# A change to a kernel

A Trainium2 kernel in raw Bass. Each change is traced through the code before it is run; then its result is given, and at the end why.

## The inputs

From the reference program:

~~~python
kernel_name = 'mk_vit_tower_d1_tok_img4096_r4_70a930'
~~~

The reference program's inputs, by name, type and shape:

~~~text
x: float32 [16, 128, 64, 2]
L0_tok_log_dt: float32 [128]
L0_tok_B: float32 [128, 64, 2]
L0_tok_inv_A_real: float32 [128, 64]
L0_tok_A_imag: float32 [128, 64]
L0_attn_Wq: float32 [1024, 1024]
L0_attn_bq: float32 [1024]
L0_attn_Wk: float32 [1024, 1024]
L0_attn_bk: float32 [1024]
L0_attn_Wv: float32 [1024, 1024]
L0_attn_bv: float32 [1024]
L0_attn_Wo: float32 [1024, 1024]
L0_attn_bo: float32 [1024]
L0_ffn_gate_q: int32 [2752, 1024]
L0_ffn_gate_scale: float32 [2752]
L0_ffn_gate_A: float32 [1024, 32]
L0_ffn_gate_B: float32 [32, 2752]
L0_ffn_up_q: int32 [2752, 1024]
L0_ffn_up_scale: float32 [2752]
L0_ffn_up_A: float32 [1024, 32]
L0_ffn_up_B: float32 [32, 2752]
L0_ffn_down_q: int32 [1024, 2752]
L0_ffn_down_scale: float32 [1024]
L0_ffn_down_A: float32 [2752, 32]
L0_ffn_down_B: float32 [32, 1024]
~~~

## The kernel

This version passes the check below. Parts that the changes do not touch are left out, as marked.

~~~python
import math
from contextlib import ExitStack
import concourse.bass as bass
from concourse import mybir
F32 = mybir.dt.float32
F32R = mybir.dt.float32r
F16 = mybir.dt.float16
BF16 = mybir.dt.bfloat16
I32 = mybir.dt.int32
ALU = mybir.AluOpType
ACT = mybir.ActivationFunctionType
X = mybir.AxisListType.X
P = 128
C, H, N = 16, 128, 64
D = 1024
# ... lines 16 to 31 left out
class Chain:
# ... lines 33 to 36 left out
    def end(self, turns, n, first):
        assert self.count - first == n, (self.count - first, n)
        self.count, self.turn = first + turns * n, 0
# ... lines 40 to 47 left out
    def after(self, ins):
        self.mark(ins)
        self.wait()
# ... lines 51 to 57 left out
def ssm_and_norm(nc, ssm, cr, ci, h0_dram, xn_hi, xn_lo, ident, w_first, wv_first, b_first, first, rooms):
    sems = []
    with ExitStack() as st:
# ... lines 61 to 72 left out
        half = [sb(f"half{k}", [P, 1]) for k in range(7)]
# ... lines 74 to 76 left out
        a1, a2, at = (sb(n, [P, H, TI]) for n in ("a1", "a2", "a_tmp"))
# ... lines 78 to 112 left out
        def _(sp):
# ... lines 114 to 127 left out
        def _(pool):
# ... lines 129 to 192 left out
        def _(pe):
# ... lines 194 to 231 left out
        def _(act):
# ... lines 233 to 303 left out
        def _(dve):
# ... lines 305 to 307 left out
            for k, (above, below) in enumerate(((-1.0, 1.0), (-TWO_PI, TWO_PI), (TWO_PI, -TWO_PI), (math.pi / 2, 0.0),
                                                (0.0, math.pi / 2), (math.pi / 2, math.pi / 2), (1.0, -1.0))):
                nc.vector.memset(half[k][0:N, :], above).then_inc(s_const, 1)
                nc.vector.memset(half[k][N:P, :], below).then_inc(s_const, 1)
# ... lines 312 to 351 left out
            def rotations(k, part):
# ... lines 353 to 360 left out
                if part == 2:
                    tt(a1[:, hs, :], a1[:, hs, :], at[:, hs, :], ALU.add).then_inc(s_a, 1)
# ... lines 363 to 388 left out
            def power(u):
                dve.wait_ge(s_v1, u + 1)
                tt(v[u % 2], v[u % 2], v_second[:], ALU.add).then_inc(s_v, 1)
# ... lines 392 to 428 left out
CH = 512
NCH = TOK // CH
BPC = CH // H
# ... lines 432 to 442 left out
I = 2752
IT = -(-I // P)
FULL = I // P
REST = I - FULL * P
HB = FULL * 2 * P + P
Q_ZERO, Q_STEP, LR_SCALE = 7.5, 0.005, 0.02
# ... lines 449 to 458 stand in the diff
        self.value, self.ends, count = {}, [], 0
        for g, kind in enumerate(KINDS):
            for name in {"half": half, "whole": whole, "seven": seven}[kind]:
# ... lines 462 to 467 left out
    def end(self, g):
        return self.ends[g]
PROD = Events(("a", "b"), ("gate_a", "up_a", "gate_b", "up_b"), ("p1", "p6", "p5", "p2", "p7", "p3", "p4"))
READ = Events(("gate_a", "up_a", "gate_b", "up_b"), ("gate_a", "up_a", "gate_b", "up_b"),
              ("w1", "v", "w3", "x5", "w2", "gate_a", "x7", "gate_b", "up_a"))
LOWS = Events(("a", "b"), ("gate_a", "up_a", "gate_b", "up_b"), ("gate_a", "gate_b", "up_b", "up_a"))
TERM = Events(("a", "b"), ("gate_a", "up_a", "gate_b", "up_b"), ("gate_a",))
SNAP = Events((), (), ("gate", "up"))
class Rooms:
    def __init__(self, nc):
        self.nc, self.base = nc, -(-nc.sbuf_base // 32) * 32
        at, self.start = self.base, {}
        for name, size in (("x_hi", 32768), ("x_lo", 32768), ("w", 16384), ("wv", 16384), ("raw_v", 8192), ("raw", 8192),
                           ("v2", 16384), ("v1", 16384), ("bob", 4096), ("v0", 16384), ("prob", 16384), ("probt", 8192),
                           ("qk", 4096), ("ot", 4096), ("extra", 8192), ("small", 3936)):
            self.start[name] = at
            at += size
        self.end = at
        assert at <= nc.sbuf_usable_end, at
    def put(self, name, shape, dt, room, skip=0):
        return self.nc.alloc_sbuf_tensor_at(name, shape, dt, offset=self.start[room] + skip)
    def filler(self, room, until, skip=0):
        at, end = self.start[room] + skip, self.start[until] if until else self.end
# ... lines 491 to 550 left out
def power_of_two(chain, low, scale, top, least=1e-20):
# ... lines 552 to 558 left out
def layer(nc, t, out, first, rooms, small, xn_hi, xn_lo, ident, mask, h0_dram):
    def put(name, shape, dt, room, skip=0):
        return rooms.put(name, shape, dt, room, skip)
# ... lines 562 to 573 left out
    ot = [put(f"ot{s}", [P, BPC, 2, H], F16, "ot", 2048 * s) for s in two]
# ... lines 575 to 582 left out
    woh, wol = put("wo_hi", [P, KT, D], F16, "v0"), put("wo_lo", [P, KT, D], F16, "v2")
# ... lines 584 to 586 left out
    res = [put(f"residual{s}", [P, D], F32, "raw", 4096 * s) for s in two]
    bob = put("bo_rows", [P, D], F32, "bob")
    stats, mv, std, eps = (small("d_" + n, s) for n, s in (("stats", [P, 2, 6]), ("mv", [P, 2]), ("std", [P, 2]), ("eps", [P, 1])))
    x2_hi, x2_lo = xn_hi, xn_lo
    lowh, lowl = (put("low_" + n, [P, VPAIRS, H], F16, "extra", at) for n, at in (("hi", 0), ("lo", 2048)))
    ast = put("gu_a", [P, 2, KT, 2 * R], F16, "extra", 4096)
    araw = put("gu_a_raw", [P, KT, 2 * R], F32, "extra", 6144)
# ... lines 594 to 597 left out
    b_raw = put("gu_b_raw", [P, I], F32, "probt")
    lst = put("low_stack", [P, 2, TOK], F16, "prob")
    gs, us = ([[put(f"{n}{s}{c}", [P, CH], F32, ("prob", "probt")[s], (8192, 0)[s] + at + 2048 * c) for c in two] for s in two]
              for n, at in (("gate", 0), ("up", 4096)))
    first_g, first_u = (put(f"first_{n}", [P, CH], F32, "qk", 2048 * m) for m, n in enumerate(("gate", "up")))
    bst = put("gu_b_stack", [P, 2, I], F16, "v1")
    a_d = put("down_a", [P, IT, 2 * R], F16, "v1", 4 * I)
    scl = small("gu_scale", [P, 2, IT])
    ad_raw = put("down_a_raw", [P, IT, R], F32, "ot")
    qraw = put("q_raw", [P, 2, D], I32, "w")
    q16 = [put(f"q_f16{s}", [P, 2, D], F16, "w", 8192 + 4096 * s) for s in two]
    qsum = [put(f"q_sums{s}", [P, 4, KH * P], F16, "v0", 8192 + 4096 * s) for s in two]
    hid = [put(f"hidden{s}", [P, BPP, 2, H], F16, "v0", 4096 * s) for s in two]
# ... lines 611 to 618 stand in the diff
    bd_raw = put("down_b_raw", [P, D], F32, "ot")
    bd = [put(f"down_b{k}", [P, D], F32R, "wv", 16384 + 4096 * k) for k in two]
    inner = [put("inner_stack0", [P, TOK // 2], F32R, "bob"), put("inner_stack1", [P, TOK // 2], F32R, "prob")]
    parts = [put("hid_parts0", [P, HB], F16, "ot"), put("hid_parts1", [P, HB], F16, "w"), put("hid_parts2", [P, HB], F16, "v0")]
# ... lines 623 to 626 left out
    with ExitStack() as st:
        ps_p = [st.enter_context(nc.psum_tensor(f"ps_p{s}", [P, CH], F32)) for s in two]
        ps_s, ps_t, ps_o = (st.enter_context(nc.psum_tensor(n, s, F32)) for n, s in (
            ("ps_s", [P, HPT, CH]), ("ps_t", [P, CH]), ("ps_o", [P, CH])))
    with ExitStack() as st:
        acc = [st.enter_context(nc.psum_tensor(f"acc{s}", [P, 2, CH], F32)) for s in two]
        pn = st.enter_context(nc.psum_tensor("pn", [P, KT, P], F32))
        ps_i = [st.enter_context(nc.psum_tensor(f"ps_i{s}", [P, CH], F32)) for s in two]
    with ExitStack() as st:
        st.enter_context(nc.psum_tensor("acc_room", [P, 4, CH], F32))
        ps_l = st.enter_context(nc.psum_tensor("ps_l", [P, 2, CH], F32))
# ... lines 638 to 642 left out
    s_od, s_pool = [sem(f"c_od{s}") for s in two], sem("c_pool")
# ... lines 644 to 647 left out
    s_bob, s_res, s_acc, s_h1, s_mv, s_std, s_nrm, s_trn, s_xhi, s_xlo, s_lr, s_lowh, s_lowl = (
        sem("d_" + n) for n in ("bob", "res", "acc", "h1", "mv", "std", "nrm", "trn", "xhi", "xlo", "lr", "lowh", "lowl"))
    s_araw, s_norm, s_ups, s_ahi, s_alo, s_braw, s_bhi, s_blo, s_scl, s_scaled, s_adraw, s_adhi, s_adlo = (
# ... lines 651 to 653 left out
    s_prod, s_low, s_term, s_first, s_read, s_silu, s_hid, s_hhi, s_hlo, s_inner = (
        sem("g_" + n) for n in ("prod", "low", "term", "first", "read", "silu", "hid", "hhi", "hlo", "inner"))
    s_e1, s_e2, s_e3, s_e4 = (sem(f"g_sum{n}") for n in (1, 2, 3, 4))
    s_t1h, s_t2h, s_t3h, s_t4h, s_t1l, s_t2l, s_t3l, s_t4l = (sem(f"g_t{n}{part}") for part in ("hi", "lo") for n in (1, 2, 3, 4))
# ... lines 658 to 672 left out
    def chunk(p, c):
        return slice((2 * p + c) * CH, (2 * p + c + 1) * CH)
    def hid_at(g, c):
        return hid[g % 2][:, c * BPC:(c + 1) * BPC, 0, :], hid[g % 2][:, c * BPC:(c + 1) * BPC, 1, :]
# ... lines 677 to 683 stand in the diff
    def _(sp):
        def load(j):
            sp.wait_ge(s_wlo, 2 * j)
# ... lines 687 to 696 left out
        def store(t):
            j, c = t // NCH, t % NCH
            sp.wait_ge(s_ol, t + 1)
            sp.dma_start(o_dram[c * BPC:(c + 1) * BPC, :, j * 2 * H:(j + 1) * 2 * H].rearrange("n p f -> p n f"),
                         ot[t % 2][:].rearrange("p n a t -> p n (a t)")).then_inc(s_od[t % 2], 16)
        def load_job(q):
            if q == 0:
                sp.wait_ge(first.s_lo_v, 2 * VGROUPS)
                sp.dma_start(raw_v[0:2 * R, 0:D], t["gu_at"]).then_inc(s_job, 16)
                sp.dma_start(raw_v[:, D:D + IT * R], t["down_a"].rearrange("p i r -> p (i r)")).then_inc(s_job, 16)
                return
            sp.wait_ge(s_stat, q)
            if q == 1:
                sp.wait_ge(s_square, 1)
                sp.dma_start(raw_v[:, 0:IT * 2 * R], t["gu_bt"]).then_inc(s_job, 16)
                sp.dma_start(raw_v[:, IT * 2 * R:IT * 2 * (R + 1)], t["gu_scale"].rearrange("p m i -> p (m i)")).then_inc(s_job, 16)
# ... lines 713 to 726 left out
        def load_output(n):
            at = (KT - 1) * NCH + n // BPC
            sp.wait_ge(s_od[at % 2], 16 * (at // 2 + 1))
            if n >= 3:
                sp.wait_ge(s_acc, n - 2)
# ... lines 732 to 740 left out
        sp.dma_start(bob[:], t["b_o"]).then_inc(s_bob, 16)
# ... lines 742 to 790 left out
        for n in range(C):
# ... lines 792 to 799 left out
            if n == 7:
                sp.wait_ge(s_blo, 2)
# ... lines 802 to 805 left out
        def load_parts(n):
            sp.dma_start(parts[n % 3][:], hid_dram[n, :, :]).then_inc(s_parts[n % 3], 16)
        def load_levels(i):
# ... lines 809 to 814 stand in the diff
                sp.dma_start(qraw[:], t["gu_q"][JOBS[g + 2][0], :, :, :]).then_inc(s_qraw, 16)
            if g == SECOND:
                sp.wait_ge(s_prod, PROD.end(SECOND - 1))
# ... lines 818 to 826 stand in the diff
                for k in two:
                    sp.wait_ge(s_out[k], 16 * (SECOND // 2 + (1 - k) * (SECOND % 2)))
                load_parts(0)
            sp.wait_ge(s_hlo, 2 * g + 2)
            rows = slice(p * BPP, (p + 1) * BPP)
            if i < FULL:
# ... lines 833 to 838 left out
        sp.wait_ge(s_prod, PROD.total)
# ... lines 840 to 843 left out
        sp.wait_ge(s_inner, NJ)
        for k in two:
            sp.wait_ge(s_out[k], 16 * (NJ // 2))
# ... lines 847 to 856 left out
        for b in two:
            sp.wait_ge(s_y, C + b)
            sp.dma_start(out[C - 1, :, b * CH:(b + 1) * CH], y[(C - 1) % 2][:, b * CH:(b + 1) * CH]).then_inc(s_yout[(C - 1) % 2], 16)
# ... lines 860 to 862 left out
    def _(pool):
        def residual(n):
            pool.wait_ge(s_h0[n % 2], 16 * (n // 2 + 1))
            nc.gpsimd.tensor_tensor(res[n % 2][:], res[n % 2][:], bob[:], ALU.add).then_inc(s_res, 1)
        for s in range(STEPS):
            if s == STEPS - 1:
                pool.wait_ge(s_bob, 16)
                residual(0)
            for p in two:
                pool.wait_ge(s_max[p], s + 1)
                nc.gpsimd.tensor_tensor(prob[s % 2][p][:], prob[s % 2][p][:], bc(mx[p][:], H, 2), ALU.subtract).then_inc(s_sub[p], 1)
            if s == STEPS - 1:
                residual(1)
# ... lines 876 to 906 stand in the diff
            pool.wait_ge(s_q, g + 1)
            pool.wait_ge(s_prod, PROD.end(g - 2))
            chain.after(tt(sum1, up1, up2, ALU.add))
            chain.after(tt(sum2, sum1, gate1, ALU.subtract))
            chain.mark(tt(sum3, gate1, up1, ALU.subtract))
            tt(sum4, gate2, sum2, ALU.subtract).then_inc(s_qsum, 1)
        def low_hidden(g, c):
            pool.wait_ge(s_hhi, 2 * g + 2 - c)
            hi, lo = hid_at(g, c)
            tt(lo, us[g % 2][c][:].rearrange("p (n t) -> p n t", t=H), hi, ALU.subtract).then_inc(s_hlo, 1)
# ... lines 917 to 935 stand in the diff
                p, k = sum_at(g)
                if (g - SEVENS) % 4 == 0:
                    sum_one(p, k)
                    sum_three(p, k)
                if (g - SEVENS) % 4 == 2:
# ... lines 941 to 950 stand in the diff
            pool.wait_ge(s_h1d[n % 2], 16 * (n // 2 + 1))
            pool.wait_ge(s_lrt, n + 1)
            nc.gpsimd.tensor_tensor(lrt[n % 2][:], lrt[n % 2][:], h1d[n % 2][:], ALU.add).then_inc(s_sum, 1)
    @block.tensor
    def _(pe):
        def products(t, m, start, end):
            n, j, c = place(t, m), t // NCH, t % NCH
            tok = slice(c * CH, (c + 1) * CH)
            out = ps_p[n % 2]
            for k in range(start, end):
# ... lines 961 to 964 left out
            if end == KT:
# ... lines 966 to 1053 left out
        def output(n, b, start, end):
# ... lines 1055 to 1069 left out
            if b == 1 and end == KT:
                last.then_inc(s_acc, 1)
        def to_features(n):
            pe.wait_ge(s_nrm, n + 1)
            if n:
                pe.wait_ge(s_xlo, n)
# ... lines 1076 to 1080 left out
        def low_rank(v):
# ... lines 1082 to 1088 left out
            pe.wait_ge(s_xlo, 2 * v + 2)
# ... lines 1090 to 1129 left out
        for g, kind in enumerate(KINDS):
# ... lines 1131 to 1133 left out
            elif kind == "whole":
                reads.update({k: READ(g, n) for k, n in enumerate(("gate_a", "up_a", "gate_b", "up_b"))})
            else:
                reads.update({0: READ(g, "gate_a"), 2: READ(g, "gate_b"), 1 + 2 * (g % 2): READ(g, "up_a")})
        def free(g, bank):
            if bank in last_read[g]:
                pe.wait_ge(s_read, last_read[g][bank])
        def all_features(g, m, bank, p, c):
            free(g, bank)
            for k in range(KT):
                lev = q16[g % 2][:, m, k * P:(k + 1) * P]
                nc.tensor.matmul(banks[bank], lev, x2_hi[:, k, chunk(p, c)], start=(k == 0), stop=False)
                last = nc.tensor.matmul(banks[bank], lev, x2_lo[:, k, chunk(p, c)], start=False, stop=(k == KT - 1))
            last.then_inc(s_prod, 1)
        def half_features(bank, lev, hi, lo, adds):
# ... lines 1149 to 1153 left out
            last.then_inc(s_prod, 1)
        def low(g, m, c, bank):
            i, p = JOBS[g]
            nc.tensor.matmul(ps_l[:, bank, :], bst[:, m, i * P:(i + 1) * P], lst[:, m, chunk(p, c)], start=True, stop=True).then_inc(s_low, 1)
        def low_half(g, c):
            p = JOBS[g][1]
            for m in two:
                last = nc.tensor.matmul(ps_l[REST * m:REST * m + REST, c, :], bst[:, m, FULL * P:I], lst[:, m, chunk(p, c)], start=True, stop=True)
# ... lines 1162 to 1168 stand in the diff
                pe.wait_ge(s_adlo, 1)
            count = 2 if i < FULL else 1
            for part in range(count):
                for c in two:
                    last = nc.tensor.matmul(ps_i[p][64 * c:64 * c + 64, :], a_d[:, i, :], hid[g % 2][:, c * BPC:(c + 1) * BPC, part, :],
                                            start=(first_one and part == 0), stop=(last_one and part == count - 1))
            last.then_inc(s_inner, 1)
# ... lines 1176 to 1182 left out
        pe.wait_ge(s_blo, 4)
        pe.wait_ge(s_xlo, C)
# ... lines 1185 to 1188 left out
        pe.wait_ge(s_lst[1], 16 * 16)
        pe.wait_ge(s_term, TERM(0, "gate_a"))
        low(0, 0, 1, 0)
# ... lines 1192 to 1198 stand in the diff
            low(g, 0, 0, 0)
            all_features(g, 1, 1, 0, 0)
            pe.wait_ge(s_term, TERM(g - 1, "up_b"))
            low(g, 1, 0, 1)
# ... lines 1203 to 1223 stand in the diff
            a, b, side = chunk(p, 0), chunk(p, 1), 1 + 2 * (g % 2)
            q, sums, fresh = q16[g % 2], qsum[g % 2], g in (SEVENS, SECOND)
            one, two_ = slice(0, KH), slice(KH, KT)
            left, right = slice(0, KH * P), slice(KH * P, D)
            pe.wait_ge(s_q, g + 1)
            if g == SEVENS:
                pe.wait_ge(s_term, TERM(g - 1, "b"))
            else:
                pe.wait_ge(s_read, READ(g - 1, "w2"))
            low(g, 0, 0, 0)
# ... lines 1234 to 1239 stand in the diff
            free(g, side)
            half_features(side, sums[:, 1, :], x2_hi[:, one, b], x2_lo[:, one, b], False)
            pe.wait_ge(s_term, TERM(g, "gate_a"))
            low(g, 1, 1, 0)
            if fresh:
                pe.wait_ge(s_t1l, KH * (p + 1))
            free(g, 2)
            half_features(2, sums[:, 0, :], t1[p][0], t1[p][1], False)
            pe.wait_ge(s_first, SNAP(g, "up"))
            half_features(0, q[:, 0, right], x2_hi[:, two_, a], x2_lo[:, two_, a], True)
            pe.wait_ge(s_read, READ(g, "w1"))
            low(g, 1, 0, 1)
            if fresh:
                pe.wait_ge(s_t3l, KH * (p + 1))
            pe.wait_ge(s_read, READ(g, "v"))
# ... lines 1255 to 1261 stand in the diff
            half_features(side, q[:, 1, right], t4[p][0], t4[p][1], True)
        def down(n, start, end, halves=two):
            if start == 0 and halves[0] == 0:
                if n == 0:
                    pe.wait_ge(s_lev, IT)
                    pe.wait_ge(s_parts[0], 16)
                    pe.wait_ge(s_read, READ(NJ - 1, "gate_a"))
                else:
                    pe.wait_ge(s_parts[n % 3], 16 * (n // 3 + 1))
                    if n == 1:
                        pe.wait_ge(s_read, READ.total)
                    else:
                        pe.wait_ge(s_y1, n - 1)
            for i in range(start, end):
                for part in two if i < FULL else (0,):
                    at = slice((2 * i + part) * P, (2 * i + part + 1) * P)
                    for b in halves:
                        last = nc.tensor.matmul(acc[n % 2][:, b, :], parts[n % 3][:, at], levels[i][:, b * CH:(b + 1) * CH],
                                                start=(i == 0 and part == 0), stop=(i == FULL))
            return last
        def low_term(n):
            if n == 0:
                pe.wait_ge(s_bd, 1)
                pe.wait_ge(s_read, READ.total)
            else:
                pe.wait_ge(s_lrt, n)
            pe.wait_ge(s_ist, n // BPC + 1)
            for b in two:
# ... lines 1290 to 1295 stand in the diff
        down(0, 16, IT).then_inc(s_main, 1)
        for n in range(1, C - 1):
            down(n, 0, IT // 2)
            low_term(n)
            down(n, IT // 2, IT).then_inc(s_main, 1)
        down(C - 1, 0, IT // 2, (0,))
        low_term(C - 1)
        down(C - 1, IT // 2, IT, (0,)).then_inc(s_main, 1)
        down(C - 1, 0, IT, (1,)).then_inc(s_main, 1)
    @block.scalar
    def _(act):
# ... lines 1307 to 1411 left out
        def high_features(n):
            act.wait_ge(s_trn, n + 1)
            nc.scalar.activation(x2_hi[:, :, tokens(n)], pn[:], ACT.Copy).then_inc(s_xhi, 1)
# ... lines 1415 to 1421 left out
        def convert(g):
            act.wait_ge(s_qraw, 16 * (g + 1))
            if g >= 2:
                act.wait_ge(s_prod, PROD.end(g - 2))
# ... lines 1426 to 1442 left out
            if n == 7:
                act.wait_ge(s_adraw, 16)
                nc.scalar.activation(a_d[:, :, 0:R], ad_raw[:], ACT.Copy, scale=ups[:, 3:4]).then_inc(s_adhi, 1)
# ... lines 1446 to 1459 stand in the diff
            act.wait_ge(s_prod, PROD(g, "p1"))
            act.wait_ge(s_read, READ(g - 1, "up_b" if g == SEVENS else "w2"))
            nc.scalar.activation(first_g[:], acc[0][:, 0, :], ACT.Copy, scale=scl[:, 0, i:i + 1]).then_inc(s_first, 1)
            nc.scalar.activation(first_u[:], acc[0][:, 0, :], ACT.Copy, scale=scl[:, 1, i:i + 1]).then_inc(s_first, 1)
        def gate(g, c):
            act.wait_ge(s_read, READ(g, ("gate_a", "gate_b")[c]))
            rows = rows_of(g)
            nc.scalar.activation(gs[g % 2][c][rows, :], gs[g % 2][c][rows, :], ACT.Silu).then_inc(s_silu, 1)
        def high_hidden(g, c):
# ... lines 1469 to 1471 left out
                act.wait_ge(s_inner, g - 1)
            rows = rows_of(g)
# ... lines 1474 to 1479 stand in the diff
            bank, to = ps_i[c // 2], inner[c // 2]
            act.wait_ge(s_inner, SECOND if c < 2 else NJ)
            if c < 2:
                act.wait_ge(s_t4l, 2 * KH)
            else:
                act.wait_ge(s_low, LOWS.total)
            nc.scalar.activation(to[row:row + R, tok], bank[row:row + R, :], ACT.Copy).then_inc(s_iact, 1)
            nc.scalar.activation(to[row + R:row + 2 * R, tok], bank[row:row + R, :], ACT.Copy).then_inc(s_iact, 1)
            other = 96 if c % 2 == 0 else 32
            nc.scalar.activation(to[other:other + R, tok], bank[row + R:row + 2 * R, :], ACT.Copy).then_inc(s_iact, 1)
        act.wait_ge(s_scaled, 1)
        act.wait_ge(s_trn, C)
        act.wait_ge(s_acc, C)
# ... lines 1493 to 1504 stand in the diff
            else:
                term(g, 0, 0, 0)
            if g:
                gate(g - 1, 1)
            if kind == "seven":
                first_product(g)
            if g:
                high_hidden(g - 1, 1)
# ... lines 1513 to 1541 stand in the diff
            gate(g, 0)
        gate(NJ - 1, 1)
        high_hidden(NJ - 1, 1)
        high_hidden(NJ - 1, 0)
        act.wait_ge(s_hlo, 2 * NJ)
# ... lines 1547 to 1556 left out
    def _(dve):
        chain = Chain(dve, s_dve)
        tt, ts, stt = nc.vector.tensor_tensor, nc.vector.tensor_scalar, nc.vector.scalar_tensor_tensor
# ... lines 1560 to 1574 left out
        def low(t, m, out, high):
            n = place(t, m)
            dve.wait_ge(s_hi, n + 1)
            stt(out[:], ps_p[n % 2][:], put_bias[:, m, t // NCH:t // NCH + 1], high[:], ALU.add, ALU.subtract).then_inc(s_lo, 1)
# ... lines 1579 to 1582 left out
        def masked(t, p):
# ... lines 1584 to 1588 left out
            stt(prob[t % 2][p][:], ps_s[:, 2 * p:2 * p + 2, :].rearrange("p a (b k) -> p (a b) k", k=H), score_scale[:, j:j + 1],
                bc(mask[:], 2 * BPC, 1), ALU.mult, ALU.add).then_inc(s_mask[p], 1)
# ... lines 1591 to 1604 left out
        def low_output(t):
            dve.wait_ge(s_ox, t + 1)
            stt(ot[t % 2][:, :, 1, :], ps_o[:].rearrange("p (n t) -> p n t", t=H), first.put_v[:, t // NCH:t // NCH + 1],
                ot[t % 2][:, :, 0, :], ALU.add, ALU.subtract).then_inc(s_ol, 1)
        def statistics(q):
            dve.wait_ge(s_job, 16 * (2 * q + 2) if q < 2 else 64 + 16 * (q - 1))
            if q == 0:
                reduce(stat[:, 5:6], raw_v[:, D:D + IT * R], X, ALU.max, apply_absolute_value=True).then_inc(s_stat, 1)
# ... lines 1613 to 1725 left out
        def add_residual(n):
            dve.wait_ge(s_acc, n + 1)
            dve.wait_ge(s_res, n + 1)
            if n >= 2:
                dve.wait_ge(s_h1out[n % 2], 16 * (n // 2))
            stt(h1[n % 2][:], acc[n % 2][:].rearrange("p b n -> p (b n)"), wo_back[:], res[n % 2][:], ALU.mult, ALU.add).then_inc(s_h1, 1)
# ... lines 1732 to 1741 left out
        def low_features(n):
            dve.wait_ge(s_xhi, n + 1)
            tt(x2_lo[:, :, tokens(n)], pn[:], x2_hi[:, :, tokens(n)], ALU.subtract).then_inc(s_xlo, 1)
# ... lines 1745 to 1765 left out
        def low_b(m):
            dve.wait_ge(s_bhi, m + 1)
            for group in (1, 3):
                r = slice(R * group, R * group + R)
                stt(bst[r, m, :], b_raw[r, :], ups[r, 1 + m:2 + m], bst[r, m, :], ALU.mult, ALU.subtract).then_inc(s_blo, 1)
# ... lines 1771 to 1778 left out
        for n in range(2, C):
# ... lines 1780 to 1792 left out
            if n == 8:
                dve.wait_ge(s_adhi, 1)
                stt(a_d[:, :, R:2 * R], ad_raw[:], ups[:, 3:4], a_d[:, :, 0:R], ALU.mult, ALU.subtract).then_inc(s_adlo, 1)
        low_features(C - 1)
        def whole(g, c, m):
            i = JOBS[g][0]
            name = ("gate_", "up_")[m] + "ab"[c]
            dve.wait_ge(s_prod, PROD(g, name))
            dve.wait_ge(s_term, TERM(g, name))
            to = (gs, us)[m][g % 2][c]
            stt(to[:], banks[2 * c + m], scl[:, m, i:i + 1], to[:], ALU.mult, ALU.add).then_inc(s_read, 1)
        def half(g, c):
            dve.wait_ge(s_prod, PROD(g, "ab"[c]))
            dve.wait_ge(s_term, TERM(g, "ab"[c]))
# ... lines 1807 to 1809 left out
            stt(gs[g % 2][c][0:REST, :], bank[0:REST, :], half_scl[0:REST, :], term[0:REST, :], ALU.mult, ALU.add).then_inc(s_read, 1)
            stt(us[g % 2][c][0:REST, :], bank[REST:P, :], half_scl[REST:P, :], term[REST:P, :], ALU.mult, ALU.add).then_inc(s_read, 1)
        def first_and_low(g, name, m, c, bank):
# ... lines 1813 to 1816 left out
            stt((gs, us)[m][g % 2][c][:], ps_l[:, bank, :], b_back[:, m:m + 1], (first_g, first_u)[m][:],
                ALU.mult, ALU.add).then_inc(s_read, 1)
        def add_product(g, name, product, behind, bank, m, c):
            i = JOBS[g][0]
            dve.wait_ge(s_prod, PROD(g, product))
            dve.wait_ge(s_read, READ(g, behind))
            to = (gs, us)[m][g % 2][c]
            stt(to[:], banks[bank], scl[:, m, i:i + 1], to[:], ALU.mult, ALU.add).then_inc(s_read, 1)
        def hidden(g, c):
            rows = rows_of(g)
            dve.wait_ge(s_silu, 2 * g + 1 + c)
            dve.wait_ge(s_read, READ(g, "up_a" if c == 0 else "gate_b" if KINDS[g] == "seven" else "up_b"))
            tt(us[g % 2][c][rows, :], gs[g % 2][c][rows, :], us[g % 2][c][rows, :], ALU.mult).then_inc(s_hid, 1)
        def low_hidden(g, c):
# ... lines 1831 to 1833 left out
            if KINDS[g] == "whole":
                tt(lo, up[:].rearrange("p (n t) -> p n t", t=H), hi, ALU.subtract).then_inc(s_hlo, 1)
            else:
# ... lines 1837 to 1866 stand in the diff
            at = 64 - row
            dve.wait_ge(s_iact, 3 * c + 3)
            tt(to[at:at + R, tok], bank[row:row + R, :], to[row:row + R, tok].bitcast(F32), ALU.subtract).then_inc(s_ist, 1)
        banks = [acc[k // 2][:, k % 2, :] for k in four]
        for g in range(NJ):
            kind, before = KINDS[g], KINDS[g - 1] if g else None
            if before == "seven":
                add_product(g - 1, "up_a", "p4", "w2", 1 + 2 * ((g - 1) % 2), 1, 0)
            if g:
                hidden(g - 1, 1)
                hidden(g - 1, 0)
            if kind == "whole":
# ... lines 1879 to 1884 stand in the diff
            else:
                first_and_low(g, "w1", 0, 1, 1)
                add_product(g, "v", "p6", "w1", 1 + 2 * (g % 2), 0, 1)
# ... lines 1888 to 1898 stand in the diff
            elif kind == "half":
                half(g, 1)
            else:
# ... lines 1902 to 1904 left out
                dve.wait_ge(s_term, TERM(g, "gate_a"))
                add_product(g, "gate_a", "p2", "w1", 0, 0, 0)
                add_product(g, "x7", "p7", "x5", 1 + 2 * (g % 2), 1, 1)
                if SEVENS <= g < SEVENS + 4 * KH:
                    p, k = sum_at(g)
                    if (g - SEVENS) % 4 == 1:
                        low_one(p, k)
                        sum_two(p, k)
                    if (g - SEVENS) % 4 == 2:
                        low_three(p, k)
                        sum_four(p, k)
                if g == SECOND + 3:
# ... lines 1917 to 1924 left out
                if g == SECOND + 2:
# ... lines 1926 to 1931 left out
        def scale_sums(n, b, last):
# ... lines 1933 to 1940 left out
            tt(y[n % 2][:, cols], y[n % 2][:, cols], lrt[n % 2][:, cols], ALU.add).then_inc(s_y, 1)
# ... lines 1942 to 1951 left out
def vit_tower(nc, t, out):
# ... lines 1953 to 1959 left out
    with nc.Block() as block:
        @block.sync
        def _(sp):
# ... lines 1963 to 1969 left out
def layouts(v):
    import numpy as np
    def padded(a, axis):
        room = list(a.shape)
        room[axis] = IT * P - a.shape[axis]
# ... lines 1975 to 1993 left out
    at = np.arange(P)
# ... lines 1995 to 2030 left out
~~~

## The check

Each version is built for the chip and then run in the instruction-level simulator with its race detector on. The run must end, and the outputs must be finite and agree with the reference within bounds. A version can fail by a data race, a semaphore race, a deadlock, NaN or inf, wrong values, a read of memory that it has not written, or a refusal by the build. The simulator fills memory that was never written with NaN and refuses most reads of bytes that still belong to an earlier tile. The race detector takes semaphore waits and drains, with what follows from them, as order. Queue order serves between TensorE's matmuls and transposes, except in the row-tile case below; on another engine it does not order a compute instruction's write after an earlier compute instruction's read, whatever the distance. It also counts as data races, when nothing orders them, two engines on one PSUM bank and 32-partition quadrant, reads included; two matmuls from different row tiles of one tiling mode into one bank and quadrant; and two Pool instructions in which different Q7 cores both read or both write the same 16 partitions, the cores being counted from each operand's start partition. A wait on an engine's compute instruction covers its earlier compute instructions. Most reads of SBUF or PSUM bytes last written under another tensor's name are refused, padding included.

## Change 1, to the kernel above

~~~diff
--- before.py
+++ after.py
@@ -449,10 +449,11 @@
 PAIRS = NCH // 2
 BPP = C // PAIRS
 KH = KT // 2
-JOBS = [(0, 0), (1, 0), (2, 0), (FULL, 0), (FULL, 1)] + [(i, 0) for i in range(3, FULL)] + [(i, 1) for i in range(FULL)]
-KINDS = ["half" if i == FULL else "whole" if g < 3 else "seven" for g, (i, _) in enumerate(JOBS)]
-SEVENS = 5
-SECOND = 5 + FULL - 3
+JOBS = [(0, 0), (1, 0), (FULL, 0), (FULL, 1)] + [(i, 0) for i in range(2, FULL)] + [(i, 1) for i in range(FULL)]
+KINDS = ["half" if i == FULL else "whole" if g < 2 else "seven" for g, (i, _) in enumerate(JOBS)]
+SEVENS = 4
+SECOND = SEVENS + FULL - 2
+TWICE = (6, 12, 18)
 NJ = len(JOBS)
 class Events:
     def __init__(self, half, whole, seven):
@@ -611,8 +612,13 @@
     q_zero = small("q_zero", [P, 1])
     t1, t3, t4 = ([[put(f"x_sum{n}{p}{part}", [P, KH, CH], F16, "wv", 24576 * p + 8192 * at + 4096 * part) for part in two] for p in two]
                   for at, n in enumerate((1, 3, 4)))
-    e1, e3, e4 = put("sum1", [P, CH], F32, "ot"), put("sum3", [P, CH], F32, "ot", 2048), put("sum4", [P, CH], F32, "bob")
-    e2 = [put(f"sum2{k}", [P, CH], F32, "extra", 2048 * k) for k in range(KH)]
+    e1 = [[put(f"sum1{p}{k}", [P, CH], F32, *at) for k, at in enumerate(rooms_of)] for p, rooms_of in enumerate((
+        (("ot", 0), ("ot", 2048), ("qk", 0), ("qk", 2048)), (("ot", 0),) * KH))]
+    e3 = [[put(f"sum3{p}{k}", [P, CH], F32, *at) for k, at in enumerate(rooms_of)] for p, rooms_of in enumerate((
+        [("probt", 2048 * k) for k in range(KH)], (("ot", 2048),) * KH))]
+    e2 = [[put(f"sum2{p}{k}", [P, CH], F32, room, 2048 * k) for k in range(KH)] for p, room in enumerate(("v2", "extra"))]
+    e4 = [[put(f"sum4{p}{k}", [P, CH], F32, room, at * k + base) for k in range(KH)] for p, (room, at, base) in enumerate((
+        ("v2", 2048, 8192), ("bob", 0, 0)))]
     level_room = put("down_levels", [P, 6, D], F16, "wv")
     levels = [(x2_hi, x2_lo)[i // KT][:, i % KT, 0:D] if i < 2 * KT else level_room[:, i - 2 * KT, :] for i in range(IT)]
     levels_raw = put("down_raw", [P, D], I32, "wv", 12288)
@@ -677,7 +683,7 @@
     def rows_of(g):
         return slice(0, REST if KINDS[g] == "half" else P)
     def sum_at(g):
-        return (0, g) if g < KH else (1, (g - SEVENS) // 4)
+        return 1, (g - SEVENS) // 4
     block_stack = ExitStack()
     block = block_stack.enter_context(nc.Block())
     @block.sync
@@ -809,6 +815,7 @@
             if i:
                 sp.wait_ge(s_lev, i)
             sp.dma_start(levels_raw[:], t["down_q"][:, i, :]).then_inc(s_lraw, 16)
+        level = 0
         for g, (i, p) in enumerate(JOBS):
             if g + 2 < NJ:
                 sp.wait_ge(s_q, g + 2)
@@ -818,9 +825,11 @@
                 for done in (s_t1l, s_t3l, s_e2):
                     sp.wait_ge(done, 2 * KH)
                 sp.dma_start(bd_raw[:], t["down_b"]).then_inc(s_bdraw, 16)
-                load_levels(0)
             if g >= SECOND:
-                load_levels(g - SECOND + 1)
+                for _ in range(2 if g - SECOND in TWICE else 1):
+                    if level < IT:
+                        load_levels(level)
+                        level += 1
             if g == SECOND + 6:
                 sp.wait_ge(s_bd, 1)
                 sp.wait_ge(s_t2l, 2 * KH)
@@ -876,31 +885,31 @@
             for p in two:
                 pool.wait_ge(s_rc[p], s + 1)
                 nc.gpsimd.tensor_tensor(prob[s % 2][p][:], prob[s % 2][p][:], bc(sm[p][:], H, 2), ALU.mult).then_inc(s_prob[p], 1)
-        for n in range(2, C):
-            residual(n)
         chain = Chain(pool, s_pool)
         tt = nc.gpsimd.tensor_tensor
         def sum_one(p, k):
             a, b, n = chunk(p, 0), chunk(p, 1), p * KH + k
-            if n:
+            to = e1[p][k]
+            if p:
                 pool.wait_ge(s_t1l, n)
-            chain.after(tt(e1[:], x2_hi[:, k, b], x2_hi[:, k, a], ALU.subtract))
-            chain.after(tt(e1[:], e1[:], x2_lo[:, k, b], ALU.add))
-            tt(e1[:], e1[:], x2_lo[:, k, a], ALU.subtract).then_inc(s_e1, 1)
+            chain.after(tt(to[:], x2_hi[:, k, b], x2_hi[:, k, a], ALU.subtract))
+            chain.after(tt(to[:], to[:], x2_lo[:, k, b], ALU.add))
+            tt(to[:], to[:], x2_lo[:, k, a], ALU.subtract).then_inc(s_e1, 1)
         def sum_three(p, k):
             b, n = chunk(p, 1), p * KH + k
-            if n:
+            to = e3[p][k]
+            if p:
                 pool.wait_ge(s_t3l, n)
                 pool.wait_ge(s_e2, n)
-            chain.after(tt(e3[:], x2_hi[:, KH + k, b], x2_hi[:, k, b], ALU.subtract))
-            chain.after(tt(e3[:], e3[:], x2_lo[:, KH + k, b], ALU.add))
-            tt(e3[:], e3[:], x2_lo[:, k, b], ALU.subtract).then_inc(s_e3, 1)
+            chain.after(tt(to[:], x2_hi[:, KH + k, b], x2_hi[:, k, b], ALU.subtract))
+            chain.after(tt(to[:], to[:], x2_lo[:, KH + k, b], ALU.add))
+            tt(to[:], to[:], x2_lo[:, k, b], ALU.subtract).then_inc(s_e3, 1)
         def low_two(p, k):
             pool.wait_ge(s_t2h, p * KH + k + 1)
-            tt(x2_lo[:, k, chunk(p, 1)], e2[k][:], x2_hi[:, k, chunk(p, 1)], ALU.subtract).then_inc(s_t2l, 1)
+            tt(x2_lo[:, k, chunk(p, 1)], e2[p][k][:], x2_hi[:, k, chunk(p, 1)], ALU.subtract).then_inc(s_t2l, 1)
         def low_four(p, k):
             pool.wait_ge(s_t4h, p * KH + k + 1)
-            tt(t4[p][1][:, k, :], e4[:], t4[p][0][:, k, :], ALU.subtract).then_inc(s_t4l, 1)
+            tt(t4[p][1][:, k, :], e4[p][k][:], t4[p][0][:, k, :], ALU.subtract).then_inc(s_t4l, 1)
         def level_sums(g):
             gate1, gate2, up1, up2 = (q16[g % 2][:, m, at * KH * P:(at + 1) * KH * P] for m in two for at in two)
             sum1, sum2, sum3, sum4 = (qsum[g % 2][:, k, :] for k in four)
@@ -917,19 +926,29 @@
         def convert_levels(i):
             pool.wait_ge(s_lraw, 16 * (i + 1))
             nc.gpsimd.tensor_scalar(levels[i], levels_raw[:], Q_ZERO, None, ALU.subtract).then_inc(s_lev, 1)
-        pool.wait_ge(s_adlo, 1)
+        for n in range(2, C):
+            residual(n)
+            if n in (10, 11):
+                pool.wait_ge(s_adlo, 1)
+                pool.wait_ge(s_xlo, BPP)
+                sum_one(0, 2 * n - 20)
+                sum_one(0, 2 * n - 19)
+            if n in (12, 13):
+                pool.wait_ge(s_blo, 4)
+                sum_three(0, 2 * n - 24)
+                sum_three(0, 2 * n - 23)
+        level = 0
         for g in range(NJ):
-            pool.wait_ge(s_xlo, C if g else BPP)
+            pool.wait_ge(s_xlo, C)
             if g > SEVENS:
                 low_hidden(g - 1, 1)
                 low_hidden(g - 1, 0)
             if SEVENS <= g + 1 < NJ:
                 level_sums(g + 1)
-            if g < KH:
-                sum_one(0, g)
-                sum_three(0, g)
-                low_four(0, g)
-            if g == KH:
+            if g == 1:
+                for k in range(KH):
+                    low_four(0, k)
+            if g == SEVENS - 1:
                 for k in range(KH):
                     low_two(0, k)
             if SEVENS <= g < SEVENS + 4 * KH:
@@ -941,10 +960,11 @@
                     low_two(p, k)
                 if (g - SEVENS) % 4 == 3:
                     low_four(p, k)
-            if g == SECOND:
-                convert_levels(0)
-            if g >= SECOND:
-                convert_levels(g - SECOND + 1)
+            if g > SECOND:
+                for _ in range(2 if g - SECOND in TWICE else 1):
+                    if level < IT:
+                        convert_levels(level)
+                        level += 1
         low_hidden(NJ - 1, 1)
         low_hidden(NJ - 1, 0)
         for n in range(C):
@@ -1162,7 +1182,7 @@
             last.then_inc(s_low, 1)
         def inner_product(g):
             i, p = JOBS[g]
-            first_one, last_one = g in (0, 4), g in (SECOND - 1, NJ - 1)
+            first_one, last_one = g in (0, SEVENS - 1), g in (SECOND - 1, NJ - 1)
             pe.wait_ge(s_hlo, 2 * g + 2)
             if g == 0:
                 pe.wait_ge(s_lowl, VPAIRS)
@@ -1192,7 +1212,7 @@
         pe.wait_ge(s_term, TERM(0, "up_a"))
         low(0, 1, 1, 1)
         low_rank(VPAIRS - 1)
-        for g in range(1, 3):
+        for g in (1,):
             pe.wait_ge(s_q, g + 1)
             all_features(g, 0, 0, 0, 0)
             pe.wait_ge(s_term, TERM(g - 1, "gate_b"))
@@ -1203,21 +1223,20 @@
             all_features(g, 0, 2, 0, 1)
             pe.wait_ge(s_term, TERM(g, "gate_a"))
             low(g, 0, 1, 0)
-            inner_product(g - 1)
             all_features(g, 1, 3, 0, 1)
             pe.wait_ge(s_term, TERM(g, "up_a"))
             low(g, 1, 1, 1)
-        for g in (3, 4):
+        for g in (2, 3):
             p = JOBS[g][1]
             pe.wait_ge(s_q, g + 1)
             all_features(g, 0, 0, p, 0)
             for c in two:
                 pe.wait_ge(s_lst[2 * p + c], 16 * 16)
-            pe.wait_ge(s_term, TERM(g - 1, "gate_b" if g == 3 else "a"))
+            pe.wait_ge(s_term, TERM(g - 1, "gate_b" if g == 2 else "a"))
             low_half(g, 0)
-            inner_product(g - 1)
+            inner_product(g - 2)
             all_features(g, 0, 2, p, 1)
-            pe.wait_ge(s_term, TERM(g - 1, "up_b" if g == 3 else "b"))
+            pe.wait_ge(s_term, TERM(g - 1, "up_b" if g == 2 else "b"))
             low_half(g, 1)
         for g in range(SEVENS, NJ):
             p = JOBS[g][1]
@@ -1234,6 +1253,7 @@
             low(g, 0, 1, 1)
             free(g, 0)
             half_features(0, q[:, 0, left], x2_hi[:, one, a], x2_lo[:, one, a], False)
+            inner_product(g - 2)
             pe.wait_ge(s_qsum, g - SEVENS + 1)
             if fresh:
                 pe.wait_ge(s_t2l, KH * (p + 1))
@@ -1255,7 +1275,6 @@
             half_features(side, sums[:, 2, :], t3[p][0], t3[p][1], True)
             pe.wait_ge(s_read, READ(g, "x5"))
             half_features(2, sums[:, 3, :], x2_hi[:, two_, b], x2_lo[:, two_, b], True)
-            inner_product(g - 1)
             if fresh:
                 pe.wait_ge(s_t4l, KH * (p + 1))
             pe.wait_ge(s_read, READ(g, "x7"))
@@ -1290,6 +1309,7 @@
                 last = nc.tensor.matmul(ps_l[:, b, :], inner[n // BPP][:, tokens(n % BPP)], bd[n // BPC % 2][:, b * CH:(b + 1) * CH], start=True, stop=True)
             last.then_inc(s_dlr, 1)
         down(0, 0, 8)
+        inner_product(NJ - 2)
         inner_product(NJ - 1)
         down(0, 8, 16)
         low_term(0)
@@ -1446,14 +1466,19 @@
         high_features(C - 1)
         def term(g, m, c, bank):
             act.wait_ge(s_low, LOWS(g, ("gate_", "up_")[m] + "ab"[c]))
+            if g == 1:
+                act.wait_ge(s_t3l, KH)
+                act.wait_ge(s_e2, KH)
             if g >= 2:
                 act.wait_ge(s_hlo, 2 * g - 2)
             to = (gs, us)[m][g % 2][c]
             nc.scalar.activation(to[:], ps_l[:, bank, :], ACT.Copy, scale=b_back[:, m:m + 1]).then_inc(s_term, 1)
         def term_half(g, c):
             act.wait_ge(s_low, LOWS(g, "ab"[c]))
-            if g == 4:
-                act.wait_ge(s_read, READ(3, ("up_a", "up_b")[c]))
+            if g == 2:
+                act.wait_ge(s_t1l, KH)
+            else:
+                act.wait_ge(s_read, READ(2, ("up_a", "up_b")[c]))
             nc.scalar.activation((first_g, first_u)[c][:], ps_l[:, c, :], ACT.Copy, scale=half_back[:]).then_inc(s_term, 1)
         def first_product(g):
             i = JOBS[g][0]
@@ -1474,6 +1499,9 @@
             nc.scalar.activation(hid_at(g, c)[0][rows, :, :], us[g % 2][c][rows, :].rearrange("p (n t) -> p n t", t=H), ACT.Copy).then_inc(s_hhi, 1)
         def high_sum(p, k, sums, to, done, made):
             act.wait_ge(made, p * KH + k + 1)
+            if p:
+                act.wait_ge(s_t2l, KH)
+                act.wait_ge(s_t4l, KH)
             nc.scalar.activation(to, sums, ACT.Copy).then_inc(done, 1)
         def inner_parts(c):
             row, tok = 64 * (c % 2), slice(c % 2 * CH, (c % 2 + 1) * CH)
@@ -1493,12 +1521,16 @@
         act.wait_ge(s_h1, C)
         for k in two:
             act.wait_ge(s_h1out[k], 16 * (C // 2))
+        for k in range(KH):
+            high_sum(0, k, e1[0][k][:], t1[0][0][:, k, :], s_t1h, s_e1)
         for g in range(NJ):
             kind = KINDS[g]
             if kind == "whole":
                 term(g, 0, 0, 0)
                 term(g, 1, 0, 1)
                 if g == 0:
+                    for k in range(KH):
+                        high_sum(0, k, e3[0][k][:], t3[0][0][:, k, :], s_t3h, s_e3)
                     high_low(VPAIRS - 1)
             elif kind == "half":
                 term_half(g, 0)
@@ -1513,29 +1545,27 @@
                 high_hidden(g - 1, 0)
             if 2 <= g + 1 < NJ:
                 convert(g + 1)
-            if g < KH:
-                high_sum(0, g, e1[:], t1[0][0][:, g, :], s_t1h, s_e1)
-                high_sum(0, g, e3[:], t3[0][0][:, g, :], s_t3h, s_e3)
-            if g == KH:
-                act.wait_ge(s_prod, PROD.end(3))
+            if g == SEVENS - 1:
+                act.wait_ge(s_prod, PROD.end(2))
                 for k in range(KH):
-                    high_sum(0, k, e2[k][:], x2_hi[:, k, chunk(0, 1)], s_t2h, s_e2)
+                    high_sum(0, k, e2[0][k][:], x2_hi[:, k, chunk(0, 1)], s_t2h, s_e2)
             if kind == "whole":
                 term(g, 0, 1, 0)
                 term(g, 1, 1, 1)
             elif kind == "half":
                 term_half(g, 1)
-            if g < KH:
-                high_sum(0, g, e4[:], t4[0][0][:, g, :], s_t4h, s_e4)
+            if g == 1:
+                for k in range(KH):
+                    high_sum(0, k, e4[0][k][:], t4[0][0][:, k, :], s_t4h, s_e4)
             if SEVENS <= g < SEVENS + 4 * KH:
                 p, k = sum_at(g)
                 if (g - SEVENS) % 4 == 1:
-                    high_sum(p, k, e1[:], t1[p][0][:, k, :], s_t1h, s_e1)
-                    high_sum(p, k, e3[:], t3[p][0][:, k, :], s_t3h, s_e3)
+                    high_sum(p, k, e1[p][k][:], t1[p][0][:, k, :], s_t1h, s_e1)
+                    high_sum(p, k, e3[p][k][:], t3[p][0][:, k, :], s_t3h, s_e3)
                 if (g - SEVENS) % 4 == 2:
-                    high_sum(p, k, e2[k][:], x2_hi[:, k, chunk(p, 1)], s_t2h, s_e2)
+                    high_sum(p, k, e2[p][k][:], x2_hi[:, k, chunk(p, 1)], s_t2h, s_e2)
                 if (g - SEVENS) % 4 == 3:
-                    high_sum(p, k, e4[:], t4[p][0][:, k, :], s_t4h, s_e4)
+                    high_sum(p, k, e4[p][k][:], t4[p][0][:, k, :], s_t4h, s_e4)
             if g == SECOND + 1:
                 inner_parts(0)
                 inner_parts(1)
@@ -1837,30 +1867,30 @@
                 tt(hi[REST:P, :, :], up[0:REST, :].rearrange("p (n t) -> p n t", t=H), hi[0:REST, :, :], ALU.subtract).then_inc(s_hlo, 1)
         def low_one(p, k):
             dve.wait_ge(s_t1h, p * KH + k + 1)
-            tt(t1[p][1][:, k, :], e1[:], t1[p][0][:, k, :], ALU.subtract).then_inc(s_t1l, 1)
+            tt(t1[p][1][:, k, :], e1[p][k][:], t1[p][0][:, k, :], ALU.subtract).then_inc(s_t1l, 1)
         def low_three(p, k):
             dve.wait_ge(s_t3h, p * KH + k + 1)
-            tt(t3[p][1][:, k, :], e3[:], t3[p][0][:, k, :], ALU.subtract).then_inc(s_t3l, 1)
+            tt(t3[p][1][:, k, :], e3[p][k][:], t3[p][0][:, k, :], ALU.subtract).then_inc(s_t3l, 1)
         def sum_two(p, k):
             a, n = chunk(p, 0), p * KH + k
             dve.wait_ge(s_e3, n + 1)
             if n == 0:
+                dve.wait_ge(s_acc, C)
+            if n == KH:
                 for c in range(NCH):
                     dve.wait_ge(s_lst[c], 16 * 16)
                 dve.wait_ge(s_lowl, VPAIRS)
-            if p:
-                dve.wait_ge(s_t2l, k + 1)
-            chain.after(tt(e2[k][:], e3[:], x2_hi[:, k, a], ALU.add))
-            tt(e2[k][:], e2[k][:], x2_lo[:, k, a], ALU.add).then_inc(s_e2, 1)
+            to = e2[p][k]
+            chain.after(tt(to[:], e3[p][k][:], x2_hi[:, k, a], ALU.add))
+            tt(to[:], to[:], x2_lo[:, k, a], ALU.add).then_inc(s_e2, 1)
         def sum_four(p, k):
             a, n = chunk(p, 0), p * KH + k
             dve.wait_ge(s_e2, n + 1)
-            if n:
+            if p:
                 dve.wait_ge(s_t4l, n)
-            else:
-                dve.wait_ge(s_res, C)
-            chain.after(tt(e4[:], x2_hi[:, KH + k, a], e2[k][:], ALU.subtract))
-            tt(e4[:], e4[:], x2_lo[:, KH + k, a], ALU.add).then_inc(s_e4, 1)
+            to = e4[p][k]
+            chain.after(tt(to[:], x2_hi[:, KH + k, a], e2[p][k][:], ALU.subtract))
+            tt(to[:], to[:], x2_lo[:, KH + k, a], ALU.add).then_inc(s_e4, 1)
         def inner_low(c):
             bank, to = ps_i[c // 2], inner[c // 2]
             tok, row = slice(c % 2 * CH, (c % 2 + 1) * CH), 64 * (c % 2)
@@ -1879,6 +1909,11 @@
                 whole(g, 0, 0)
                 whole(g, 0, 1)
                 if g == 0:
+                    for k in range(KH):
+                        low_one(0, k)
+                    for k in range(KH):
+                        low_three(0, k)
+                        sum_two(0, k)
                     low_low(VPAIRS - 1)
             elif kind == "half":
                 half(g, 0)
@@ -1888,11 +1923,9 @@
             if before in ("whole", "half"):
                 low_hidden(g - 1, 1)
                 low_hidden(g - 1, 0)
-            if g < KH:
-                low_one(0, g)
-                low_three(0, g)
-                sum_two(0, g)
-                sum_four(0, g)
+            if g == 1:
+                for k in range(KH):
+                    sum_four(0, k)
             if kind == "whole":
                 whole(g, 1, 0)
                 whole(g, 1, 1)
~~~

### Trace

1. Hunks in order.
 - JOBS/KINDS: two whole jobs, halves at g=2,3, SEVENS=4, SECOND=4+21-2=23, NJ=44, TWICE added.
 - e1, e3, e2, e4: per-(p,k) tensors. For p=0, e1 is in ot and qk, e3 in probt, e2 and e4 in v2.
 - sum_at: always p=1.
 - sp: level loads counted, doubled at TWICE.
 - pool: sum_one at n=10,11 and sum_three at n=12,13 inside the residual loop; low_four at g=1; low_two at g=3; converts from g>SECOND.
 - PE: inner_product moved to g-2.
 - act: t1 highs before the loop, t3 in g=0, t2 in g=3, t4 in g=1; new waits in term, term_half, high_sum.
 - dve: low_one, low_three, sum_two in g=0; sum_four in g=1; waits changed.

2. Job counts. 2+2+19+21=44 jobs, and SECOND is 23 as before (5+21-3). The p=0 accumulation runs from g=0 to 22 and p=1 from g=3 to 43, so `first_one` in (0, 3) and `last_one` in (22, 43) are right.

3. inner_product. Calls are 0 at g=2, 1 at g=3, 2..41 at g=4..43, then 42 and 43 after `down(0, 0, 8)`. Each job is met once. high_hidden(g) waits `s_inner, g - 1`, that is inner(g-2), before reusing hid[g%2]; act does this in its iteration g+1 and PE did inner(g-2) at g. Inner(g-2) needs s_hlo 2g-2, made one iteration earlier. inner_parts(0) at g=24 needs inner(22), issued by PE at g=24 on nothing that act makes later. No cycle.

4. Did the old inner placement carry an order for half(2,0), which overwrites gs[0] and us[0] after low_hidden(0) on the same engine? In dve iteration 2, `hidden(1, 1)` waits READ(1,"up_b"), an increment behind low_hidden(0); a wait covers earlier instructions. For half(3,0), hidden(2,1) waits READ(2,"up_b"), which lies behind low_hidden(1). Both are ordered.

5. Levels. sp has 21 iterations plus 3 extra = 24 slots for IT=22; pool has 20+3=23. At offset 6 sp loads 6, then 7 on s_lev 7; pool at offset 6 converts 5 and 6. At offset 12 sp loads 13 and 14, pool converts 12 and 13. At 18 sp loads 20 and 21, pool converts 19 and 20; pool at 19 converts 21. sp at g waits for pool's iteration g, whose inputs come from earlier sp iterations. It advances.

6. v2. wo_lo is read by the output matmuls until s_acc C; `if n == 0: dve.wait_ge(s_acc, C)` guards e2[0], and sum_four follows. t3[1] starts at wv+32768, which is v2 byte 0 (16384+8192+8192 before it), and t4[1] at v2 byte 8192, over e2[0] and e4[0]. `if p: act.wait_ge(s_t2l, KH)` and s_t4l KH precede those writes; s_t4l is behind sum_four's reads too.

7. probt. e3[0] fills 0..8191, the bytes of gs[1] and us[1]. term at g=1 waits s_t3l and s_e2 for KH, so all readers are done. first_g and first_u in qk overwrite e1[0][2..3]; term_half(2) waits `s_t1l, KH`. The dropped s_res wait for bob is replaced by add_residual(15), which waits s_res 16 on dve.

8. Act and dve order in g=0. act's t1 highs need only pool; the t3 highs follow term gate_a and up_a, and dve's `whole(0,0,0)`, `whole(0,0,1)` need exactly those terms. dve's low_one then low_three close without waiting on act's gate_b. Pool's g=1 low_four waits for act g=1, which needs dve's sum_four and PE g=1, neither of which needs pool there. The t2 overwrite of x2_hi chunk b waits `PROD.end(2)`, and the last p=0 use before sevens is g=2.

9. The earlier tenant of the e1 and e3 rooms. `b_raw = put("gu_b_raw", [P, I], F32, "probt")` takes 2752*4=11008 bytes. probt holds 8192 and qk is the next room, so b_raw also occupies qk 0..2815. e1[0][2] is qk 0..2047 and e1[0][3] is qk 2048..4095: both overlap b_raw, the second by 768 bytes. The older ot tenants for e1[0][0..1] are covered: ad_raw by s_adlo.

10. Which wait frees b_raw for sum_one(0,2) and (0,3), at n=11 (2*11-20=2)? The block `if n in (10, 11)` waits only `s_adlo, 1` and `s_xlo, BPP`. The wait `s_blo, 4`, naming the last reads of b_raw, comes only at n=12, ahead of sum_three. Pool therefore writes the tail before its own explicit wait for it.

11. Can s_adlo imply s_blo 4? It is raised by dve at n==8, so it covers low_b(1) only if that precedes it on dve. The placement of low_b(1) is in lines left out. What is printed: sp at its n==7 waits `s_blo, 2`, consistent with reloading b_raw for the second matrix there; high_b and low_b for m=1 must follow that load. Unless sp runs well ahead, low_b(1) then falls near or after dve n=8. s_xlo 8 is low_features(7), around the same place. The separate later wait for s_blo 4 also suggests a later event. No other printed line between pool's n=10 and n=11 names b_raw's readers; residual(11) only adds s_h0, whose load gating is left out.

12. Forecast. Jobs, levels, inner products and the v2, probt and first_g reuse close. The riskiest access is the pool write of e1[0][2] in qk, over b_raw's tail. If low_b(1) is not ahead of s_adlo, the race detector meets an unordered pool write against dve or act reads of b_raw, or its DMA write. A data race is the likeliest failure, with a pass left open because the deciding dve lines are not shown.

Verdict before the run: it fails with a data race (chance of passing: 46 in 100).

### Result

The version failed with a data race.

~~~text
RaceCondition: Single-core race (core 0)
WRITE(sum102_1992) without proper synchronization with prior op READ(gu_b_raw_1954) which is Activation instruction #558, but this WRITE is only synchronized with Activation instructions through #556.
Prior Instruction I-18223 : ACT Activation wait:S[g_ups]>=1 out=[dt.float16@gu_b_stack_1966_set+2752:[[5504, 128], [1, 2752]]] in=[dt.float32@gu_b_raw_1954_set:[[2752, 128], [1, 2752]], 0, dt.float32@g_up_1944_set+2:[[4, 128], [1, 1]], 0] func=ActivationFunctionType.Copy  update:S[g_bhi]++1
Current Instruction I-3024 :  PL TensorTensor wait:S[d_xlo]>=8 out=[dt.float32@sum102_1992_set:[[512, 128], [1, 512]]] in=[dt.float16@x_hi_64_set+4608:[[16384, 128], [1, 512]], dt.float16@x_hi_64_set+4096:[[16384, 128], [1, 512]]] op=AluOpType.subtract  update:S[c_pool]++1
~~~

## Trying a fix

Steps 9 to 11 found this fault. `sum102` is e1[0][2] at qk 0, under the tail of `gu_b_raw`. Activation #558, which raises `g_bhi`, still reads it, while Pool's `d_xlo` wait reaches only #556. `sum103` overlaps too. Both need `s_blo, 4`, already waited for at n=12.

~~~diff
--- before.py
+++ after.py
@@ -929,11 +929,12 @@
         for n in range(2, C):
             residual(n)
-            if n in (10, 11):
+            if n == 10:
                 pool.wait_ge(s_adlo, 1)
                 pool.wait_ge(s_xlo, BPP)
-                sum_one(0, 2 * n - 20)
-                sum_one(0, 2 * n - 19)
+                sum_one(0, 0)
+                sum_one(0, 1)
             if n in (12, 13):
                 pool.wait_ge(s_blo, 4)
+                sum_one(0, n - 10)
                 sum_three(0, 2 * n - 24)
                 sum_three(0, 2 * n - 23)
~~~

Both qk sums now follow `s_blo, 4`; `low_b(1)` raises it after waiting for `s_bhi` 2, so the Activation read and the Vector reads are covered. Pool still makes four first sums in order, and Activation needs them only after `s_h1, C`. The wait keeps its place at n=12, so it adds no new blocking point. Later reuse of v2, probt or the hidden rooms might still hide a second fault, but the printed waits appear to close those. Chance of passing: 72 in 100.

The patched version passed the check.

The run confirms that `sum_one(0, 2)` and `sum_one(0, 3)` are now ordered after the reads of `b_raw`; it was not run on a chip. The patch cures the fault. "`d_xlo` wait reaches only #556" says too much: the message gives #556 as the reach of the write's whole order. Given up is the early place of two sums, now behind `residual(12)` and `residual(13)`. A wait inside `sum_one` for p = 0, k >= 2 could serve too.

## Why change 1 failed

The deciding rule is the check's: accesses of two engines to the same bytes, at least one of them a write, race unless waits or drains, with what follows from them, order them. The Trainium skill, on the architecture, calls unsynced concurrent access a real hazard. In the older kernel `e1` lay in `ot` alone, so these sums never touched `b_raw` and needed no wait for its readers. An early write would spoil B factors on a chip (not run).

The trace in hindsight. The forecast was right. Steps 9 and 10 decided it, and both hold. One sentence of step 5 is false: pool's inputs do not always come from earlier sp iterations. At offsets 6, 12 and 18 the second conversion takes the level that sp loads first in that same iteration (level 6 at offset 6). That load waits only for the conversion of the level before it, which sp loaded an iteration earlier, and it precedes the load that waits for its own conversion, so the conclusion that the levels advance still holds. Step 11 rested on left-out lines: the place of the m=1 conversion on Activation and `low_b(1)` on Vector. Its doubt is settled for Activation. The message does not name the Vector reads in `low_b(1)`; they come after Activation #558 through the wait for `s_bhi` 2, so the write was not ordered after them either. Step 12's alternative of the DMA write is not what was reported. The patched version passed, so the reuse of v2, probt and the hidden rooms showed no second fault.

To carry over. When a buffer moves into a room, or its first write moves earlier, add up the bytes of the room's older tenants and of tensors starting in the rooms before it, since one may spill over. Then find, before that write, the waits that cover the last accesses of each tensor that overlaps.
